# A change to a kernel

A Trainium2 kernel in Tile for eight cores. Each change is traced through the code before it is run; then its result is given, and at the end why.

## The inputs

From the reference program:

~~~python
kernel_name = 'mk_seq_preln_d1_jaxref_r4_629980'
~~~

The reference program's inputs, by name, type and shape, before any split over the cores:

~~~text
L0_attn_hidden_states: bfloat16 [4, 1024, 512]
L0_attn_q_w: bfloat16 [512, 512]
L0_attn_q_b: bfloat16 [512]
L0_attn_k_w: bfloat16 [512, 512]
L0_attn_k_b: bfloat16 [512]
L0_attn_v_w: bfloat16 [512, 512]
L0_attn_v_b: bfloat16 [512]
L0_attn_o_w: bfloat16 [512, 512]
L0_attn_o_b: bfloat16 [512]
L0_ffn_gating_w: bfloat16 [512, 8]
L0_ffn_w1: bfloat16 [8, 512, 2048]
L0_ffn_b1: bfloat16 [8, 2048]
L0_ffn_w2: bfloat16 [8, 2048, 512]
L0_ffn_b2: bfloat16 [8, 512]
~~~

## The kernel

This version passes the check below. Parts that the changes do not touch are left out, as marked.

~~~python
import concourse.bass as bass
import concourse.tile as tile
from concourse import mybir
from concourse.libnrt import PhysicalAddress
from concourse.masks import make_identity
from concourse.replica_groups import logical_to_physical_core_id
BF = mybir.dt.bfloat16
F32 = mybir.dt.float32
I32 = mybir.dt.int32
U32 = mybir.dt.uint32
ALU = mybir.AluOpType
ACT = mybir.ActivationFunctionType
AX = mybir.AxisListType
P = 128
NC = 8
ALL = [list(range(8))]
CAP = 1280
NT = CAP // P
ROUNDS = [(0, 512), (512, 896), (896, 1152), (1152, 1280)]
LAST = ROUNDS[3][0]
# ... lines 21 to 32 left out
def kernel(tc, ins, outs):
# ... lines 34 to 37 left out
    with ExitStack() as ctx:
        sb = ctx.enter_context(tc.sbuf_pool(name="sb", bufs=1))
        wk = ctx.enter_context(tc.sbuf_pool(name="wk", bufs=2))
        gp = ctx.enter_context(tc.sbuf_pool(name="gp", bufs=NT))
        at_cm = tc.sbuf_pool(name="at", bufs=1)
        at = at_cm.__enter__()
        ps = ctx.enter_context(tc.psum_pool(name="ps", bufs=6))
        ps2 = ctx.enter_context(tc.psum_pool(name="ps2", bufs=2))
        pid_v = nc.vector.partition_id()
        ctx.enter_context(tc.manual_schedule(engines={ENG.PE, ENG.DVE, ENG.Activation}))
        fin_all = sb.tile([P, 4, 8, 512], BF, name="fin_all")
        x_sb = at.tile([P, 4, 512], BF, name="x_sb")
        nc.sync.dma_start(out=x_sb[:], in_=x_in[0].rearrange("(i p) d -> p i d", p=P))
        wnat = {}
        wn_all = at.tile([P, 4, 4, 512], BF, name="wn_all")
        for n in ("k", "v", "q", "o"):
# ... lines 54 to 62 stand in the diff
        nc.sync.dma_start(out=gw[:], in_=ins["L0_ffn_gating_w"][:, :].rearrange("(c p) e -> p c e", p=P))
        b1_bf = sb.tile([P, 16], BF, name="b1_bf")
        nc.sync.dma_start(out=b1_bf[:], in_=ins["L0_ffn_b1"][0].rearrange("(m p) -> p m", p=P))
        b2_bf = sb.tile([P, 512], BF, name="b2_bf")
        nc.sync.dma_start(out=b2_bf[:], in_=ins["L0_ffn_b2"][:, :].broadcast_to([P, 512]))
        w1 = sb.tile([P, 4, 2048], BF, name="w1")
        nc.sync.dma_start(out=w1[:], in_=ins["L0_ffn_w1"][0].rearrange("(c p) h -> p c h", p=P))
        w2 = sb.tile([P, 16, 512], BF, name="w2")
        nc.sync.dma_start(out=w2[:], in_=ins["L0_ffn_w2"][0].rearrange("(c p) d -> p c d", p=P))
        ones = sb.tile([P, P], BF, name="ones")
        nc.vector.memset(ones[:], 1.0)
        neghalf = sb.tile([P, 4], F32, name="neghalf")
        nc.vector.memset(neghalf[:], -0.5)
        ident = sb.tile([P, P], BF, name="ident")
        make_identity(nc, ident[:])
        warm = ps2.tile([P, P], F32, name="warm", tag="s")
        for _ in range(48):
            nc.tensor.matmul(warm[:], lhsT=ones[:], rhs=ones[:], start=True, stop=True)
        warm_a = wk.tile([P, 4], F32, name="warm_a")
        nc.scalar.activation(out=warm_a[:], in_=neghalf[:], func=ACT.Exp)
        vaug = at.tile([P, 4, 16, 33], BF, name="vaug")
# ... lines 84 to 87 left out
        def evac(out_ap, in_ap):
            ecnt[0] += 1
            if ecnt[0] % 2:
                nc.scalar.copy(out=out_ap, in_=in_ap)
            else:
                nc.vector.tensor_copy(out=out_ap, in_=in_ap)
        def ln_stats(srcs, name):
            n = len(srcs)
            mv = wk.tile([P, n, 2], F32, name=name + "_mv")
            for k, src in enumerate(srcs):
                st = wk.tile([P, 6], F32, name=name + "_st")
                nc.vector.bn_stats(out=st[:], in_=src)
                nc.vector.bn_aggr(out=mv[:, k, :], in_=st[:])
            ve = wk.tile([P, n], F32, name=name + "_ve")
            nc.vector.tensor_scalar(out=ve[:], in0=mv[:, :, 1], scalar1=1e-5, scalar2=None, op0=ALU.add)
            rs = wk.tile([P, n], F32, name=name + "_rs")
# ... lines 104 to 106 left out
        def w_transpose(n, engines):
            wT[n] = at.tile([P, 4, 512], BF, name="wT_" + n)
            for c in range(4):
                pt = ps.tile([P, 4, P], BF, name="pt", tag="mm")
                for o in range(4):
                    nc.tensor.transpose(pt[:, o, :], wnat[n][:, o, c * P:(c + 1) * P], ident[:])
                if engines[c] == "a":
                    nc.scalar.copy(out=wT[n][:, c, :], in_=pt[:].rearrange("p a b -> p (a b)"))
                else:
                    nc.vector.tensor_copy(out=wT[n][:, c, :], in_=pt[:].rearrange("p a b -> p (a b)"))
# ... lines 117 to 137 stand in the diff
        iota_i = sb.tile([P, P], I32, name="iota_i")
        nc.gpsimd.iota(iota_i[:], pattern=[[1, P]], base=0, channel_multiplier=0)
        iota8 = sb.tile([P, 4, 8], F32, name="iota8")
        nc.gpsimd.tensor_copy(out=iota8[:], in_=iota_i[:, 0:8].unsqueeze(1).broadcast_to([P, 4, 8]))
        qb = sb.tile([P, 4], F32, name="qb")
        nc.gpsimd.tensor_copy(out=qb[:], in_=qb_bf[:])
        b1 = sb.tile([P, 16], F32, name="b1")
        nc.gpsimd.tensor_copy(out=b1[:], in_=b1_bf[:])
        notfirst = sb.tile([P, 8, 32], F32, name="notfirst")
        nc.gpsimd.memset(notfirst[:], 1.0)
        nc.gpsimd.memset(notfirst[:, :, 0:1], 0.0)
        iota_s = sb.tile([32, CAP], F32, name="iota_s")
        nc.gpsimd.iota(iota_s[:], pattern=[[1, CAP]], base=0, channel_multiplier=0, allow_small_or_imprecise_dtypes=True)
        sval = sb.tile([P, NT], F32, name="sval")
        nc.gpsimd.iota(sval[:], pattern=[[P, NT]], base=0, channel_multiplier=1, allow_small_or_imprecise_dtypes=True)
# ... lines 153 to 158 stand in the diff
            e = wk.tile([P, 512], BF, name="elu_e")
            r = wk.tile([P, 512], BF, name="elu_r")
            if bias is None:
                nc.scalar.activation(out=e[:], in_=src, func=ACT.Exp)
                nc.vector.tensor_scalar(out=r[:], in0=src, scalar1=0.0, scalar2=None, op0=ALU.max)
            else:
                nc.scalar.activation(out=e[:], in_=src, func=ACT.Exp, bias=bias)
                nc.vector.tensor_scalar(out=r[:], in0=src, scalar1=bias, scalar2=0.0, op0=ALU.add, op1=ALU.max)
            nc.vector.scalar_tensor_tensor(out=dst, in0=e[:], scalar=1.0, in1=r[:], op0=ALU.min, op1=ALU.add)
        kp = at.tile([P, 4, 512], BF, name="kp", tag="kp")
        for i in range(4):
            pk = ps.tile([P, 512], F32, name="pk", tag="mm")
            for c in range(4):
                nc.tensor.matmul(pk[:], lhsT=xnT[:, c, i * P:(i + 1) * P], rhs=wT["k"][:, c, :],
# ... lines 173 to 184 stand in the diff
            pkv = ps2.tile([32, 8, 33], F32, name="pkv", tag="s")
            for h in range(8):
                hh = g * 8 + h
                for i in range(4):
                    nc.tensor.matmul(pkv[:, h, :], lhsT=kp[:, i, hh * 32:(hh + 1) * 32], rhs=vaug[:, i, hh, :],
                                     start=(i == 0), stop=(i == 3))
            nc.vector.tensor_copy(out=kv[:, g * 264:(g + 1) * 264], in_=pkv[:].rearrange("p a b -> p (a b)"))
        kv_all = at.tile([32, 8, 16 * 33], BF, name="kv_all")
        with tc.collective(replica_groups=ALL, shared_outs=[kv_all[:]], sems=1) as cc:
            inc = cc.remote_dma_broadcast_einops(kv_all[:], kv[:], remote_sem=cc.sems[0], repeat="R p f -> S p R f")
            cc.wait_inc(cc.sems[0], inc, acquire=[kv_all[:]])
        qpT = at.tile([P, 4, 512], BF, name="qpT")
        for m in range(4):
            pq = ps.tile([P, 512], F32, name="pq", tag="mm")
            for c in range(4):
                nc.tensor.matmul(pq[:], lhsT=wT["q"][:, c, m * P:(m + 1) * P], rhs=xnT[:, c, :],
# ... lines 201 to 225 stand in the diff
        nc.vector.tensor_tensor(out=kvs[:].rearrange("p a b c -> p (a b c)").unsqueeze(1),
                                in0=kv_pair[:, bass.ds(pair, 1), 0, :],
                                in1=kv_pair[:, bass.ds(pair, 1), 1, :], op=ALU.add)
        for r in range(4):
# ... lines 230 to 243 stand in the diff
            for g in range(2):
                pn = ps.tile([P, 2, 132], F32, name="pn", tag="mm")
                for m2 in range(2):
                    m = g * 2 + m2
                    nc.tensor.matmul(pn[:, m2, :], lhsT=qpT[:, m, i * P:(i + 1) * P], rhs=bd[:, m, :], start=True, stop=True)
                nc.vector.tensor_scalar(out=z[:, 2 * g:2 * g + 2, :], in0=pn[:, :, 128:132], scalar1=1e-6, scalar2=None, op0=ALU.add)
                pa.append(pn)
            rz = wk.tile([P, 4, 4], F32, name="rz")
            nc.vector.reciprocal(out=rz[:], in_=z[:])
            an = wk.tile([P, 4, 4, 32], BF, name="an")
            for g in range(2):
                nc.vector.tensor_tensor(out=an[:, 2 * g:2 * g + 2], in0=pa[g][:, :, 0:128].rearrange("p m (r e) -> p m r e", r=4),
                                        in1=rz[:, 2 * g:2 * g + 2, :].unsqueeze(3).broadcast_to([P, 2, 4, 32]), op=ALU.mult)
            an_t[i] = an
        def s2(i):
            pt = ps.tile([P, 4, P], BF, name="pt", tag="mm")
            for m in range(4):
                nc.tensor.transpose(pt[:, m, :], an_t[i][:, m].rearrange("p r e -> p (r e)"), ident[:])
# ... lines 262 to 286 stand in the diff
                pt = ps.tile([P, 4, P], BF, name="pt", tag="mm")
# ... lines 288 to 327 stand in the diff
                cc.remote_dma_broadcast_einops(xs[h].rearrange("r p t d -> r p (t d)"),
                                               xnb[:, 2 * h:2 * h + 2, :].rearrange("p i d -> p (i d)"),
                                               remote_sem=cc.sems[2 * h], repeat="R p f -> S R p f")
                if h == 0:
                    cc.remote_dma_broadcast_einops(cum_all[:], cumT[:], remote_sem=cc.sems[1], repeat="R p f -> S p R f")
            cc.wait_inc(cc.sems[0], 16, acquire=[xs[0]])
            cc.wait_inc(cc.sems[1], 16, acquire=[cum_all[:]])
            cc.wait_inc(cc.sems[2], 16, acquire=[xs[1]])
        ptab = ps2.tile([32, 132], F32, name="ptab", tag="s")
        for c in range(8):
            nc.tensor.matmul(ptab[:, 0:128], lhsT=W1s[:, c, :], rhs=cum_all[:, c, :], start=(c == 0), stop=(c == 7))
        for c in range(8):
            nc.tensor.matmul(ptab[:, 128:129], lhsT=W2s[:, c, :], rhs=cum_all[:, c, 127:128], start=(c == 0), stop=(c == 7))
        bT = sb.tile([32, 1], F32, name="bT")
        nc.vector.tensor_copy(out=bT[:], in_=ptab[:, 128:129])
        bTi = sb.tile([32, 2], I32, name="bTi")
        nc.vector.tensor_copy(out=bTi[:, 0:1], in_=ptab[:, 128:129])
        nc.scalar.copy(out=tab[:, 0:128], in_=ptab[:, 0:128])
        eT = sb.tile([32, 1], F32, name="eT")
        nc.vector.tensor_tensor(out=eT[:], in0=bT[:], in1=ptab[:, 127:128], op=ALU.add)
        nc.vector.tensor_scalar(out=bTi[:, 1:2], in0=bTi[:, 0:1], scalar1=127, scalar2=None, op0=ALU.bitwise_and)
        nc.vector.tensor_copy(out=tab[:, 131:132], in_=bTi[:, 1:2])
        nc.vector.tensor_tensor(out=tab[:, 130:131], in0=bT[:], in1=bTi[:, 1:2], op=ALU.subtract)
# ... lines 351 to 358 stand in the diff
                                           op0=ALU.is_lt, op1=ALU.mult)
# ... lines 360 to 377 stand in the diff
        xgs = []
        for T in range(NT):
            xg = ff.tile([P, 512], BF, name=f"xg{T}")
# ... lines 381 to 386 stand in the diff
        nc.scalar.activation(out=ex[:], in_=md[:], func=ACT.Exp)
        ssum = sb.tile([P, 4], F32, name="ssum")
        nc.vector.tensor_reduce(out=ssum[:], in_=ex[:], axis=AX.X, op=ALU.add)
        rsum = sb.tile([P, 4], F32, name="rsum")
        nc.vector.reciprocal(out=rsum[:], in_=ssum[:])
        g = sb.tile([P, 4, 2], F32, name="g")
        nc.vector.tensor_tensor(out=g[:], in0=ex[:, :, 0:2], in1=rsum[:].unsqueeze(2).broadcast_to([P, 4, 2]), op=ALU.mult)
        gs = sb.tile([P, 4], F32, name="gs")
        nc.vector.tensor_reduce(out=gs[:], in_=g[:], axis=AX.X, op=ALU.add)
        nc.vector.tensor_scalar(out=gs[:], in0=gs[:], scalar1=1e-8, scalar2=None, op0=ALU.add)
# ... lines 397 to 399 left out
        nc.vector.tensor_tensor(out=wgt[:], in0=g[:], in1=gr[:].unsqueeze(2).broadcast_to([P, 4, 2]), op=ALU.mult)
        dmask = sb.tile([32, 8, 8, 4], BF, name="dmask")
        nc.vector.tensor_tensor(
            out=dmask[:],
            in0=ident[0:32, 0:32].rearrange("k (i e) -> k e i", e=8).unsqueeze(2).broadcast_to([32, 8, 8, 4]),
            in1=cum_all[:, :, 127:128].rearrange("k c o -> k o c").unsqueeze(3).broadcast_to([32, 8, 8, 4]), op=ALU.mult)
        ptot = ps2.tile([P, 256], F32, name="ptot", tag="s")
        nc.tensor.matmul(ptot[:], lhsT=ones[0:32, :], rhs=dmask[:].rearrange("k e c i -> k (e c i)"), start=True, stop=True)
        cum = sb.tile([P, 8, 32], F32, name="cum")
        nc.vector.tensor_tensor_scan(out=cum[:].rearrange("p a b -> p (a b)"), data0=notfirst[:].rearrange("p a b -> p (a b)"),
                                     data1=ptot[:], initial=0.0, op0=ALU.mult, op1=ALU.add)
        base = sb.tile([P, 8, 32], F32, name="base")
        nc.vector.tensor_tensor(out=base[:].rearrange("p a b -> p (a b)"), in0=cum[:].rearrange("p a b -> p (a b)"),
                                in1=ptot[:], op=ALU.subtract)
        ppos = ps2.tile([P, 32], F32, name="ppos", tag="s")
        nc.tensor.matmul(ppos[:], lhsT=upper[:], rhs=sel[:], start=True, stop=True)
        slo = sb.tile([P, 4, 8], F32, name="slo")
        nc.vector.tensor_copy(out=slo[:], in_=base[:, :, bass.ds(pid_v * 4, 4)].rearrange("p e i -> p i e"))
        nc.vector.tensor_tensor(out=slo[:], in0=slo[:], in1=ppos[:].rearrange("p (i e) -> p i e", e=8), op=ALU.add)
# ... lines 419 to 425 stand in the diff
        nc.vector.tensor_tensor(out=wgt[:], in0=wgt[:], in1=valid[:], op=ALU.mult)
        def yrow(dst, src, cap, nm):
            sli = sb.tile([P, 8], I32, name=nm + "sli")
            nc.vector.tensor_scalar(out=sli[:].rearrange("p (a b) -> p a b", b=2), in0=src, scalar1=cap, scalar2=None, op0=ALU.min)
            q = [sb.tile([P, 8], I32, name=f"{nm}q{j}") for j in range(4)]
            nc.vector.tensor_scalar(out=q[0][:], in0=sli[:], scalar1=127, scalar2=None, op0=ALU.bitwise_and)
            nc.vector.tensor_scalar(out=q[1][:], in0=sli[:], scalar1=7, scalar2=None, op0=ALU.logical_shift_right)
            nc.vector.tensor_scalar(out=q[2][:], in0=sli[:], scalar1=63, scalar2=None, op0=ALU.bitwise_and)
            nc.vector.tensor_scalar(out=q[3][:], in0=q[0][:], scalar1=6, scalar2=None, op0=ALU.logical_shift_right)
            f = [sb.tile([P, 8], F32, name=f"{nm}f{j}") for j in range(3)]
            nc.vector.scalar_tensor_tensor(out=f[0][:], in0=q[0][:], scalar=float(NT - 1), in1=q[1][:], op0=ALU.mult, op1=ALU.add)
            nc.vector.scalar_tensor_tensor(out=f[1][:], in0=q[2][:], scalar=2.0, in1=q[3][:], op0=ALU.mult, op1=ALU.add)
            nc.vector.scalar_tensor_tensor(out=f[1][:], in0=f[1][:], scalar=float(LAST), in1=f[0][:], op0=ALU.add, op1=ALU.subtract)
            nc.vector.tensor_scalar(out=f[2][:], in0=sli[:], scalar1=float(LAST), scalar2=None, op0=ALU.is_ge)
            nc.vector.tensor_tensor(out=f[1][:], in0=f[1][:], in1=f[2][:], op=ALU.mult)
            nc.vector.tensor_tensor(out=f[0][:], in0=f[0][:], in1=f[1][:], op=ALU.add)
            nc.vector.scalar_tensor_tensor(out=dst, in0=mif[:], scalar=float(CAP),
                                           in1=f[0][:].rearrange("p (a b) -> p a b", b=2), op0=ALU.mult, op1=ALU.add)
        scap = sb.tile([P, 1], F32, name="scap")
        nc.vector.tensor_copy(out=scap[:], in_=smax[:, bass.ds(pid_v, 1)])
        yrow(pk[:, :, 256:258], slot[:], scap[:], "a")
        yrow(pk[:, :, 260:262], slot[:], float(CAP - 1), "b")
        late = sb.tile([P, 3, 8], F32, name="late")
        for g in range(3):
            nc.vector.tensor_scalar(out=late[:, g, :], in0=cum[:, :, 8 * g + 7], scalar1=float(ROUNDS[g][1]), scalar2=None,
                                    op0=ALU.is_gt)
        flag = sb.tile([P, 1], F32, name="flag")
        nc.vector.tensor_reduce(out=flag[:], in_=late[:].rearrange("p g e -> p (g e)"), axis=AX.X, op=ALU.add)
# ... lines 454 to 536 stand in the diff
                        pa = PhysicalAddress.from_phys(_peer(arm, 0), node_id=arm.node_id_4)
                        cc.remote_dma(fin_all[:, g, 2 * me:2 * me + 2, :], fin[:], remote_sem=cc.sems[5 + g],
# ... lines 539 to 549 stand in the diff
            cc.wait_inc(cc.sems[0], 16, acquire=[X1all[:, :, :, :]])
            ps_ = pid_s % 4
            for i in range(2):
                nc.sync.dma_start(
# ... lines 554 to 560 stand in the diff
                if t < 3:
                    tr(4 + t)
                ffn2(t)
# ... lines 564 to 588 stand in the diff
                gt = []
                for k in range(2):
                    gk = gp.tile([P, 512], BF, name=f"gk{t % 2}{k}", bufs=1)
                    nc.gpsimd.indirect_dma_start(out=gk[:], out_offset=None, in_=Yr,
                                                 in_offset=bass.IndirectOffsetOnAxis(ap=rf[:, k:k + 1], axis=0))
                    gt.append(gk)
# ... lines 595 to 601 stand in the diff
~~~

## The check

Each version is built for the chip and then run in the instruction-level simulator with its race detector on. The run must end, and the outputs must be finite and agree with the reference within bounds. A version can fail by a data race, a semaphore race, a deadlock, NaN or inf, wrong values, a read of memory that it has not written, or a refusal by the build. The simulator fills memory that was never written with NaN and refuses most reads of bytes that still belong to an earlier tile. Tile gives a tile its slot at its first write; tiles of one tag take their slots in the order in which the code first writes them, while other ready work may be reordered; a deadlock over slots is found when the kernel is built. The race detector takes semaphore waits and drains, with what follows from them, as order. Queue order serves between TensorE's matmuls and transposes, except in the row-tile case below; on another engine it does not order a compute instruction's write after an earlier compute instruction's read, whatever the distance. It also counts as data races, when nothing orders them, two engines on one PSUM bank and 32-partition quadrant, reads included; two matmuls from different row tiles of one tiling mode into one bank and quadrant; and two Pool instructions in which different Q7 cores both read or both write the same 16 partitions, the cores being counted from each operand's start partition. A wait on an engine's compute instruction covers its earlier compute instructions. Most reads of SBUF or PSUM bytes last written under another tensor's name are refused, padding included.

## Change 1, to the kernel above

~~~diff
--- before.py
+++ after.py
@@ -54,9 +54,11 @@
             wnat[n] = wn_all[:, len(wnat)]
             nc.scalar.dma_start(
                 out=wnat[n], in_=ins[f"L0_attn_{n}_w"][:, :].rearrange("(o p) d -> p o d", p=P))
-        brow = at.tile([1, 3, 512], BF, name="brow")
-        for j, n in enumerate(("k", "v", "o")):
+        brow = at.tile([1, 2, 512], BF, name="brow")
+        for j, n in enumerate(("k", "o")):
             nc.sync.dma_start(out=brow[0:1, j, :], in_=ins[f"L0_attn_{n}_b"][:].unsqueeze(0))
+        vb = at.tile([P, 512], BF, name="vb")
+        nc.sync.dma_start(out=vb[:], in_=ins["L0_attn_v_b"][:].unsqueeze(0).broadcast_to([P, 512]))
         qb_bf = sb.tile([P, 4], BF, name="qb_bf")
         nc.sync.dma_start(out=qb_bf[:], in_=ins["L0_attn_q_b"][:].rearrange("(m p) -> p m", p=P))
         gw = sb.tile([P, 4, 8], BF, name="gw")
@@ -117,21 +119,22 @@
         xnT = at.tile([P, 4, 512], BF, name="xnT")
         st1 = [ln_stats([x_sb[:, i0, :], x_sb[:, i0 + 1, :]], f"ln1{i0}") for i0 in (0, 2)]
         w_transpose("k", "aaaa")
+        xns = []
         for i in range(4):
             mv, rs = st1[i // 2]
             k = i % 2
-            xn = wk.tile([P, 512], BF, name="xn")
+            xn = at.tile([P, 512], BF, name=f"xn{i}")
             nc.vector.tensor_scalar(out=xn[:], in0=x_sb[:, i, :], scalar1=mv[:, k, 0:1], scalar2=rs[:, k:k + 1],
                                     op0=ALU.subtract, op1=ALU.mult)
+            xns.append(xn)
+        for i in range(4):
             pt = ps.tile([P, 4, P], BF, name="pt", tag="mm")
             for c in range(4):
-                nc.tensor.transpose(pt[:, c, :], xn[:, c * P:(c + 1) * P], ident[:])
+                nc.tensor.transpose(pt[:, c, :], xns[i][:, c * P:(c + 1) * P], ident[:])
             if i % 2:
                 nc.vector.tensor_copy(out=xnT[:, :, i * P:(i + 1) * P], in_=pt[:])
             else:
                 nc.scalar.copy(out=xnT[:, :, i * P:(i + 1) * P], in_=pt[:])
-            if i == 1:
-                w_transpose("v", "adad")
         upper = sb.tile([P, P], BF, name="upper")
         nc.gpsimd.affine_select(out=upper[:], in_=ones[:], pattern=[[1, P]], compare_op=ALU.is_gt,
                                 fill=0.0, base=0, channel_multiplier=-1)
@@ -153,6 +156,20 @@
         smax = sb.tile([P, 8], F32, name="smax")
         for g in range(4):
             nc.gpsimd.memset(smax[:, 2 * g:2 * g + 2], float(ROUNDS[g][1] - 1))
+        tab = sb.tile([32, 132], BF, name="tab")
+        ti = sb.tile([32, 2], I32, name="ti")
+        nc.gpsimd.iota(ti[:, 0:1], pattern=[[0, 1]], base=0, channel_multiplier=1)
+        nc.vector.tensor_scalar(out=ti[:, 1:2], in0=ti[:, 0:1], scalar1=3, scalar2=None, op0=ALU.bitwise_and)
+        nc.gpsimd.tensor_copy(out=tab[:, 129:130], in_=ti[:, 1:2])
+        nc.vector.tensor_tensor(out=ti[:, 0:1], in0=ti[:, 0:1], in1=ti[:, 1:2], op=ALU.subtract)
+        nc.gpsimd.tensor_scalar(out=tab[:, 128:129], in0=ti[:, 0:1], scalar1=128.0, scalar2=None, op0=ALU.mult)
+        W1s = sb.tile([32, 8, 32], BF, name="W1s")
+        nc.gpsimd.memset(W1s[:], 0.0)
+        own_e = sb.tile([32, 4], BF, name="own_e")
+        nc.vector.tensor_copy(out=own_e[:].unsqueeze(2),
+                              in_=ident[0:32, 0:32].rearrange("k (i e) -> k i e", e=8)[:, :, bass.ds(pid_v, 1)])
+        for c in range(8):
+            nc.gpsimd.tensor_copy(out=W1s[:, c, 4 * c:4 * c + 4], in_=own_e[:])
         for g in range(4):
             nc.gpsimd.memset(fin_all[:, g], 0.0)
         def elu1(dst, src, bias=None):
@@ -173,12 +190,19 @@
                                  start=(c == 0), stop=False)
             nc.tensor.matmul(pk[:], lhsT=ones[0:1, :], rhs=brow[0:1, 0, :], start=False, stop=True)
             elu1(kp[:, i, :], pk[:])
+            if i == 0:
+                w_transpose("v", "adad")
             pv = ps.tile([P, 512], F32, name="pv", tag="mm")
             for c in range(4):
                 nc.tensor.matmul(pv[:], lhsT=xnT[:, c, i * P:(i + 1) * P], rhs=wT["v"][:, c, :],
-                                 start=(c == 0), stop=False)
-            nc.tensor.matmul(pv[:], lhsT=ones[0:1, :], rhs=brow[0:1, 1, :], start=False, stop=True)
-            nc.scalar.copy(out=vaug[:, i, :, 0:32], in_=pv[:].rearrange("p (h e) -> p h e", h=16))
+                                 start=(c == 0), stop=(c == 3))
+            nc.vector.tensor_tensor(out=vaug[:, i, :, 0:32], in0=pv[:].rearrange("p (h e) -> p h e", h=16),
+                                    in1=vb[:].rearrange("p (h e) -> p h e", h=16), op=ALU.add)
+        W2s = sb.tile([32, 8, 32], BF, name="W2s")
+        nc.vector.tensor_tensor_scan(out=W2s[:].rearrange("p a b -> p (a b)"),
+                                     data0=notfirst[0:32].rearrange("p a b -> p (a b)"),
+                                     data1=W1s[:].rearrange("p a b -> p (a b)"), initial=0.0, op0=ALU.mult, op1=ALU.add)
+        nc.vector.tensor_tensor(out=W2s[:], in0=W2s[:], in1=W1s[:], op=ALU.subtract)
         w_transpose("q", "adad")
         kv = at.tile([32, 16 * 33], BF, name="kv")
         for g in range(2):
@@ -201,25 +225,6 @@
                                  start=(c == 0), stop=(c == 3))
             elu1(qpT[:, m, :], pq[:], bias=qb[:, m:m + 1])
         w_transpose("o", "aaaa")
-        tab = sb.tile([32, 132], BF, name="tab")
-        ti = sb.tile([32, 2], I32, name="ti")
-        nc.gpsimd.iota(ti[:, 0:1], pattern=[[0, 1]], base=0, channel_multiplier=1)
-        nc.vector.tensor_scalar(out=ti[:, 1:2], in0=ti[:, 0:1], scalar1=3, scalar2=None, op0=ALU.bitwise_and)
-        nc.gpsimd.tensor_copy(out=tab[:, 129:130], in_=ti[:, 1:2])
-        nc.vector.tensor_tensor(out=ti[:, 0:1], in0=ti[:, 0:1], in1=ti[:, 1:2], op=ALU.subtract)
-        nc.gpsimd.tensor_scalar(out=tab[:, 128:129], in0=ti[:, 0:1], scalar1=128.0, scalar2=None, op0=ALU.mult)
-        W1s = sb.tile([32, 8, 32], BF, name="W1s")
-        nc.gpsimd.memset(W1s[:], 0.0)
-        own_e = sb.tile([32, 4], BF, name="own_e")
-        nc.vector.tensor_copy(out=own_e[:].unsqueeze(2),
-                              in_=ident[0:32, 0:32].rearrange("k (i e) -> k i e", e=8)[:, :, bass.ds(pid_v, 1)])
-        for c in range(8):
-            nc.gpsimd.tensor_copy(out=W1s[:, c, 4 * c:4 * c + 4], in_=own_e[:])
-        W2s = sb.tile([32, 8, 32], BF, name="W2s")
-        nc.vector.tensor_tensor_scan(out=W2s[:].rearrange("p a b -> p (a b)"),
-                                     data0=notfirst[0:32].rearrange("p a b -> p (a b)"),
-                                     data1=W1s[:].rearrange("p a b -> p (a b)"), initial=0.0, op0=ALU.mult, op1=ALU.add)
-        nc.vector.tensor_tensor(out=W2s[:], in0=W2s[:], in1=W1s[:], op=ALU.subtract)
         kvs = at.tile([32, 4, 4, 33], F32, name="kvs")
         pair = pid_v // 2
         kv_pair = kv_all[:].rearrange("p (a b) f -> p a b f", b=2)
@@ -230,14 +235,13 @@
             nc.vector.tensor_copy(out=bd[32 * r:32 * r + 32, :, 32 * r:32 * r + 32], in_=kvs[:, :, r, 0:32])
             nc.scalar.copy(out=bd[32 * r:32 * r + 32, :, 128 + r:129 + r], in_=kvs[:, :, r, 32:33])
         aT = at.tile([P, 4, 512], BF, name="aT", tag="kp")
-        x1 = at.tile([P, 4, 512], F32, name="x1")
         xnb = at.tile([P, 4, 512], BF, name="xnb")
         pk = sb.tile([P, 4, 262], I32, name="pk")
         mv2 = sb.tile([P, 4, 2], F32, name="mv2")
         rs2 = sb.tile([P, 4], F32, name="rs2")
         ve2 = sb.tile([P, 4], F32, name="ve2")
         plg = ps2.tile([P, 4, 8], F32, name="plg", tag="s")
-        an_t, lo_t = {}, {}
+        an_t, lo_t, po_t, xf_t = {}, {}, {}, {}
         def s1(i):
             z = wk.tile([P, 4, 4], F32, name="z")
             pa = []
@@ -262,25 +266,36 @@
             nc.scalar.copy(out=aT[:, :, i * P:(i + 1) * P], in_=pt[:])
         def s3(i):
             po = ps.tile([P, 512], F32, name="po", tag="mm")
-            nc.tensor.matmul(po[:], lhsT=ones[0:1, :], rhs=brow[0:1, 2, :], start=True, stop=False)
+            nc.tensor.matmul(po[:], lhsT=ones[0:1, :], rhs=brow[0:1, 1, :], start=True, stop=False)
             for m in range(4):
                 nc.tensor.matmul(po[:], lhsT=aT[:, m, i * P:(i + 1) * P], rhs=wT["o"][:, m, :],
-                                 start=False, stop=(m == 3))
-            nc.vector.tensor_tensor(out=x1[:, i, :], in0=po[:], in1=x_sb[:, i, :], op=ALU.add)
+                                 start=False, stop=False)
+            nc.tensor.matmul(po[:], lhsT=ident[:], rhs=x_sb[:, i, :], start=False, stop=True)
             st = wk.tile([P, 6], F32, name="ln2_st")
-            nc.vector.bn_stats(out=st[:], in_=x1[:, i, :])
+            nc.vector.bn_stats(out=st[:], in_=po[:])
             nc.vector.bn_aggr(out=mv2[:, i, :], in_=st[:])
             nc.vector.tensor_scalar(out=ve2[:, i:i + 1], in0=mv2[:, i, 1:2], scalar1=1e-5, scalar2=None, op0=ALU.add)
             nc.gpsimd.tensor_tensor(out=rs2[:, i:i + 1], in0=ve2[:, i:i + 1], in1=neghalf[:, 0:1], op=ALU.pow)
+            po_t[i] = po
         def s5(i):
             xf = wk.tile([P, 512], F32, name="xf")
-            nc.vector.tensor_scalar(out=xf[:], in0=x1[:, i, :], scalar1=mv2[:, i, 0:1], scalar2=rs2[:, i:i + 1],
+            nc.vector.tensor_scalar(out=xf[:], in0=po_t[i][:], scalar1=mv2[:, i, 0:1], scalar2=rs2[:, i:i + 1],
                                     op0=ALU.subtract, op1=ALU.mult)
             nc.scalar.copy(out=xnb[:, i, :], in_=xf[:])
+            nc.scalar.copy(out=pk[:].bitcast(BF)[:, i, 0:512], in_=po_t[i][:])
+            xf_t[i] = xf
+        def s5b(i):
             lo = wk.tile([P, 512], BF, name="lo")
-            eng = nc.gpsimd if i < 2 else nc.vector
-            eng.tensor_tensor(out=lo[:], in0=xf[:], in1=xnb[:, i, :], op=ALU.subtract)
+            nc.vector.tensor_tensor(out=lo[:], in0=xf_t[i][:], in1=xnb[:, i, :], op=ALU.subtract)
             lo_t[i] = lo
+        lg = sb.tile([P, 4, 8], F32, name="lg")
+        mx = sb.tile([P, 4, 8], F32, name="mx")
+        mi = sb.tile([P, 4, 8], U32, name="mi")
+        def route(i):
+            if i >= 0:
+                nc.vector.tensor_copy(out=lg[:, i, :], in_=plg[:, i, :])
+                nc.vector.max(out=mx[:, i, :], in_=lg[:, i, :])
+                nc.vector.max_index(out=mi[:, i, :], in_max=mx[:, i, :], in_values=lg[:, i, :])
         def s6(i):
             hT_ = []
             for nm, src in (("hi", xnb[:, i, :]), ("lo", lo_t[i][:])):
@@ -288,40 +303,34 @@
                 for c in range(4):
                     nc.tensor.transpose(pt[:, c, :], src[:, c * P:(c + 1) * P], ident[:])
                 tt = wk.tile([P, 4, P], BF, name="gT_" + nm)
-                if nm == "hi" or i < 2:
+                if nm == "hi":
                     nc.scalar.copy(out=tt[:], in_=pt[:])
                 else:
                     nc.vector.tensor_copy(out=tt[:], in_=pt[:])
                 hT_.append(tt)
+            route(i - 1)
             k = 0
             for tt in hT_:
                 for c in range(4):
                     nc.tensor.matmul(plg[:, i, :], lhsT=tt[:, c, :], rhs=gw[:, c, :], start=(k == 0), stop=(k == 7))
                     k += 1
         Xall = nc.dram_tensor("Xall", [8, P, 4, 512], BF)
-        s1(0); s1(1); s2(0); s1(2); s2(1); s3(0); s1(3); s2(2); s3(1); s2(3); s3(2); s5(0); s5(1); s3(3)
-        s5(2); s5(3); s6(0); s6(1); s6(2); s6(3)
-        lg = sb.tile([P, 4, 8], F32, name="lg")
-        nc.vector.tensor_copy(out=lg[:], in_=plg[:])
-        mx = sb.tile([P, 4, 8], F32, name="mx")
-        mi = sb.tile([P, 4, 8], U32, name="mi")
-        for i in range(4):
-            nc.vector.max(out=mx[:, i, :], in_=lg[:, i, :])
-            nc.vector.max_index(out=mi[:, i, :], in_max=mx[:, i, :], in_values=lg[:, i, :])
+        s1(0); s1(1); s2(0); s1(2); s2(1); s3(0); s1(3); s2(2); s3(1); s5(0); s2(3); s3(2); s5b(0); s5(1); s3(3)
+        s5b(1); s5(2); s6(0); s5b(2); s5(3); s6(1); s5b(3); s6(2); s6(3)
+        route(3)
         mif = sb.tile([P, 4, 2], F32, name="mif")
         nc.vector.tensor_copy(out=mif[:], in_=mi[:, :, 0:2])
-        oh = [sb.tile([P, 4, 8], F32, name=f"oh{k}") for k in range(2)]
-        for k in range(2):
-            nc.vector.tensor_tensor(out=oh[k][:], in0=iota8[:], in1=mif[:, :, k:k + 1].broadcast_to([P, 4, 8]),
-                                    op=ALU.is_equal)
+        ohb = sb.tile([P, 2, 4, 8], F32, name="ohb")
+        nc.vector.tensor_tensor(out=ohb[:], in0=iota8[:].unsqueeze(1).broadcast_to([P, 2, 4, 8]),
+                                in1=mif[:].rearrange("p i k -> p k i").unsqueeze(3).broadcast_to([P, 2, 4, 8]), op=ALU.is_equal)
+        oh = [ohb[:, 0], ohb[:, 1]]
         sel = sb.tile([P, 32], BF, name="sel")
-        nc.vector.tensor_tensor(out=sel[:].rearrange("p (i e) -> p i e", i=4), in0=oh[0][:], in1=oh[1][:], op=ALU.add)
+        nc.vector.tensor_tensor(out=sel[:].rearrange("p (i e) -> p i e", i=4), in0=oh[0], in1=oh[1], op=ALU.add)
         pst = ps2.tile([32, P], BF, name="pst", tag="s")
         nc.tensor.transpose(pst[:], sel[:], ident[:])
         cumT = sb.tile([32, P], BF, name="cumT")
         nc.vector.tensor_tensor_scan(out=cumT[:], data0=ones[0:32, :], data1=pst[:], initial=0.0, op0=ALU.mult, op1=ALU.add)
         cum_all = sb.tile([32, 8, P], BF, name="cum_all")
-        nc.scalar.copy(out=pk[:].bitcast(BF)[:, :, 0:512], in_=x1[:])
         xs = [Xall[:, :, 2 * h:2 * h + 2, :] for h in range(2)]
         with tc.collective(replica_groups=ALL, shared_outs=[*xs, cum_all[:]], sems=3) as cc:
             for h in range(2):
@@ -351,8 +360,10 @@
         ohT = sb.tile([32, CAP], BF, name="ohT")
         geT = sb.tile([32, CAP], BF, name="geT")
         grow = sb.tile([P, NT], I32, name="grow")
-        for t0, t1 in ((0, 3), (3, 6), (6, 9), (9, 10)):
-            n = t1 - t0
+        IG = ((0, 3), (3, 6), (6, 9), (9, 10))
+        pxs = {}
+        def idx1(q):
+            t0, t1 = IG[q]
             cs = slice(t0 * P, t1 * P)
             nc.vector.tensor_scalar(out=geT[:, cs], in0=iota_s[:, cs], scalar1=bT[:], scalar2=None, op0=ALU.is_ge)
             nc.vector.scalar_tensor_tensor(out=ohT[:, cs], in0=iota_s[:, cs], scalar=eT[:], in1=geT[:, cs],
@@ -360,18 +371,24 @@
             px = ps.tile([P, 3, 132], F32, name="px", tag="mm")
             for t in range(t0, t1):
                 nc.tensor.matmul(px[:, t - t0, :], lhsT=ohT[:, t * P:(t + 1) * P], rhs=tab[:], start=True, stop=True)
+            pxs[q] = px
+        def idx2(q):
+            t0, t1 = IG[q]
+            n = t1 - t0
+            px = pxs[q]
             rr = wk.tile([P, 3], F32, name="rr")
             nc.vector.tensor_reduce(out=rr[:, 0:n], in_=px[:, 0:n, 130:132], axis=AX.X, op=ALU.add)
-            nc.vector.tensor_tensor(out=rr[:, 0:n], in0=sval[:, t0:t1], in1=rr[:, 0:n], op=ALU.subtract)
             f = wk.tile([P, 3], F32, name="fr")
             nc.vector.tensor_reduce(out=f[:, 0:n], in_=px[:, 0:n, 128:130], axis=AX.X, op=ALU.add)
+            nc.vector.tensor_tensor(out=rr[:, 0:n], in0=sval[:, t0:t1], in1=rr[:, 0:n], op=ALU.subtract)
             cn = wk.tile([P, 3], F32, name="cn")
-            junk = wk.tile([P, P], BF, name="junk")
             for j in range(n):
+                junk = wk.tile([P, P], BF, name="junk")
                 nc.vector.tensor_scalar(out=junk[:], in0=px[:, j, 0:128], scalar1=rr[:, j:j + 1], scalar2=0.0,
                                         op0=ALU.is_le, op1=ALU.add, accum_out=cn[:, j:j + 1])
             nc.vector.scalar_tensor_tensor(out=f[:, 0:n], in0=cn[:, 0:n], scalar=4.0, in1=f[:, 0:n], op0=ALU.mult, op1=ALU.add)
             nc.vector.tensor_scalar(out=grow[:, t0:t1], in0=f[:, 0:n], scalar1=4095.0, scalar2=None, op0=ALU.min)
+        idx1(0); idx1(1); idx2(0); idx1(2); idx2(1); idx1(3); idx2(2); idx2(3)
         at_cm.__exit__(None, None, None)
         ff = ctx.enter_context(tc.sbuf_pool(name="ff", bufs=1, reuse_waits="tile"))
         Xr = Xall[:, :, :, :].rearrange("r p t d -> (r p t) d")
@@ -381,6 +398,50 @@
             nc.gpsimd.indirect_dma_start(out=xg[:], out_offset=None, in_=Xr,
                                          in_offset=bass.IndirectOffsetOnAxis(ap=grow[:, T:T + 1], axis=0))
             xgs.append(xg)
+        xT = ff.tile([P, 4, CAP], BF, name="xT")
+        hT = ff.tile([P, 16, CAP], BF, name="hT")
+        y = ff.tile([P, NT, 512], BF, name="y")
+        X1all = nc.dram_tensor("X1all", [8, P, 4, 262], I32)
+        Y = nc.dram_tensor("Yall", [8, CAP, 512], BF)
+        Yr = Y[:, :, :].rearrange("r s d -> (r s) d")
+        YA = Y[:, 0:LAST, :].rearrange("r (p t) d -> r p t d", t=NT - 1)
+        YB = Y[:, LAST:CAP, :].rearrange("r (q h) d -> r q (h d)", h=2)
+        of = out[:, :, :].rearrange("b s d -> (b s) d").rearrange("(g j p) d -> p g j d", p=P, j=8)
+        pc = ff.tile([P, 4, 2, 260], I32, name="pc")
+        rowc = sb.tile([P, 4, 2, 2], I32, name="rowc")
+        wc = sb.tile([P, 4, 2, 2], F32, name="wc")
+        ylast = ff.tile([64, 2, 512], BF, name="ylast")
+        pid_s = nc.sync.partition_id()
+        def tr(T):
+            pt = ps.tile([P, 4, P], BF, name="pt", tag="mm")
+            for d in range(4):
+                nc.tensor.transpose(pt[:, d, :], xgs[T][:, d * P:(d + 1) * P], ident[:])
+            evac(xT[:, :, T * P:(T + 1) * P], pt[:])
+        def ffn1(n0, n1, only=""):
+            n = n1 - n0
+            for hc in range(16):
+                ph = ps.tile([P, 512], F32, name="ph", tag="mm")
+                for d in range(4):
+                    nc.tensor.matmul(ph[:, 0:n], lhsT=w1[:, d, hc * P:(hc + 1) * P], rhs=xT[:, d, n0:n1],
+                                     start=(d == 0), stop=(d == 3))
+                if hc % 2 or only == "a":
+                    nc.scalar.activation(out=hT[:, hc, n0:n1], in_=ph[:, 0:n], func=ACT.Relu, bias=b1[:, hc:hc + 1])
+                else:
+                    nc.vector.tensor_scalar(out=hT[:, hc, n0:n1], in0=ph[:, 0:n], scalar1=b1[:, hc:hc + 1], scalar2=0.0,
+                                            op0=ALU.add, op1=ALU.max)
+        def ffn2(t):
+            py = ps.tile([P, 512], F32, name="py", tag="mm")
+            if t == NT - 1:
+                nc.tensor.matmul(py[:], lhsT=ones[0:1, :], rhs=b2_bf[0:1, :], start=True, stop=False)
+            for hc in range(16):
+                nc.tensor.matmul(py[:], lhsT=hT[:, hc, t * P:(t + 1) * P], rhs=w2[:, hc, :],
+                                 start=(hc == 0 and t < NT - 1), stop=(hc == 15))
+            if t < NT - 1:
+                nc.vector.tensor_tensor(out=y[:, t, :], in0=py[:], in1=b2_bf[:], op=ALU.add)
+            else:
+                nc.vector.tensor_copy(out=ylast[:, 0, :], in_=py[0:64, :])
+                nc.scalar.copy(out=ylast[:, 1, :], in_=py[64:128, :])
+        tr(0); ffn1(0, P, "a"); tr(1); ffn1(P, 2 * P, "a")
         md = sb.tile([P, 4, 8], F32, name="md")
         nc.vector.tensor_tensor(out=md[:], in0=mx[:], in1=mx[:, :, 0:1].broadcast_to([P, 4, 8]), op=ALU.subtract)
         ex = sb.tile([P, 4, 8], F32, name="ex")
@@ -419,7 +480,7 @@
         slot = sb.tile([P, 4, 2], F32, name="slot")
         for k in range(2):
             tmp = sb.tile([P, 4, 8], F32, name=f"sltmp{k}")
-            nc.vector.tensor_tensor(out=tmp[:], in0=slo[:], in1=oh[k][:], op=ALU.mult)
+            nc.vector.tensor_tensor(out=tmp[:], in0=slo[:], in1=oh[k], op=ALU.mult)
             nc.vector.tensor_reduce(out=slot[:, :, k], in_=tmp[:], axis=AX.X, op=ALU.add)
         valid = sb.tile([P, 4, 2], F32, name="valid")
         nc.vector.tensor_scalar(out=valid[:], in0=slot[:], scalar1=float(CAP), scalar2=None, op0=ALU.is_lt)
@@ -454,83 +515,43 @@
         flag_i = sb.tile([P, 1], I32, name="flag_i")
         nc.vector.tensor_copy(out=flag_i[:], in_=flag[:])
         nc.vector.tensor_copy(out=pk[:].bitcast(F32)[:, :, 258:260], in_=wgt[:])
-        xT = ff.tile([P, 4, CAP], BF, name="xT")
-        hT = ff.tile([P, 16, CAP], BF, name="hT")
-        y = ff.tile([P, NT, 512], BF, name="y")
-        X1all = nc.dram_tensor("X1all", [8, P, 4, 262], I32)
-        Y = nc.dram_tensor("Yall", [8, CAP, 512], BF)
-        Yr = Y[:, :, :].rearrange("r s d -> (r s) d")
-        YA = Y[:, 0:LAST, :].rearrange("r (p t) d -> r p t d", t=NT - 1)
-        YB = Y[:, LAST:CAP, :].rearrange("r (q h) d -> r q (h d)", h=2)
-        of = out[:, :, :].rearrange("b s d -> (b s) d").rearrange("(g j p) d -> p g j d", p=P, j=8)
-        pc = ff.tile([P, 4, 2, 260], I32, name="pc")
-        rowc = sb.tile([P, 4, 2, 2], I32, name="rowc")
-        wc = sb.tile([P, 4, 2, 2], F32, name="wc")
-        ylast = ff.tile([64, 2, 512], BF, name="ylast")
-        pid_s = nc.sync.partition_id()
-        def tr(T):
-            pt = ps.tile([P, 4, P], BF, name="pt", tag="mm")
-            for d in range(4):
-                nc.tensor.transpose(pt[:, d, :], xgs[T][:, d * P:(d + 1) * P], ident[:])
-            evac(xT[:, :, T * P:(T + 1) * P], pt[:])
-        def ffn1(n0, n1):
-            n = n1 - n0
-            for hc in range(16):
-                ph = ps.tile([P, 512], F32, name="ph", tag="mm")
-                for d in range(4):
-                    nc.tensor.matmul(ph[:, 0:n], lhsT=w1[:, d, hc * P:(hc + 1) * P], rhs=xT[:, d, n0:n1],
-                                     start=(d == 0), stop=(d == 3))
-                if hc % 2:
-                    nc.scalar.activation(out=hT[:, hc, n0:n1], in_=ph[:, 0:n], func=ACT.Relu, bias=b1[:, hc:hc + 1])
-                else:
-                    nc.vector.tensor_scalar(out=hT[:, hc, n0:n1], in0=ph[:, 0:n], scalar1=b1[:, hc:hc + 1], scalar2=0.0,
-                                            op0=ALU.add, op1=ALU.max)
-        def ffn2(t):
-            py = ps.tile([P, 512], F32, name="py", tag="mm")
-            if t == NT - 1:
-                nc.tensor.matmul(py[:], lhsT=ones[0:1, :], rhs=b2_bf[0:1, :], start=True, stop=False)
-            for hc in range(16):
-                nc.tensor.matmul(py[:], lhsT=hT[:, hc, t * P:(t + 1) * P], rhs=w2[:, hc, :],
-                                 start=(hc == 0 and t < NT - 1), stop=(hc == 15))
-            if t < NT - 1:
-                nc.vector.tensor_tensor(out=y[:, t, :], in0=py[:], in1=b2_bf[:], op=ALU.add)
-            else:
-                nc.vector.tensor_copy(out=ylast[:, 0, :], in_=py[0:64, :])
-                nc.scalar.copy(out=ylast[:, 1, :], in_=py[64:128, :])
-        with tc.collective(replica_groups=ALL, shared_outs=[X1all[:, :, :, :], Y[:, :, :], fin_all[:]], sems=9) as cc:
+        with tc.collective(replica_groups=ALL, shared_outs=[X1all[:, :, :, :], Y[:, :, :], fin_all[:]], sems=10) as cc:
             def send_y(g):
                 t0, t1 = ROUNDS[g][0] // P, ROUNDS[g][1] // P
                 if g < 3:
                     cc.remote_dma_broadcast_einops(YA[:, :, t0:t1, :].rearrange("r p t d -> r p (t d)"),
                                                    y[:, t0:t1, :].rearrange("p t d -> p (t d)"),
-                                                   remote_sem=cc.sems[1 + g], repeat="R p f -> S R p f")
+                                                   remote_sem=cc.sems[1 + g], repeat="R p f -> S R p f",
+                                                   local_sem=cc.sems[9])
                 else:
                     cc.remote_dma_broadcast_einops(YB, ylast[:].rearrange("p t d -> p (t d)"),
-                                                   remote_sem=cc.sems[1 + g], repeat="R p f -> S R p f")
+                                                   remote_sem=cc.sems[1 + g], repeat="R p f -> S R p f",
+                                                   local_sem=cc.sems[9])
             def wait_y(g):
                 t0, t1 = ROUNDS[g][0] // P, ROUNDS[g][1] // P
                 cc.wait_inc(cc.sems[1 + g], 16, acquire=[YA[:, :, t0:t1, :] if g < 3 else YB])
-            gts = {}
-            last_gather = [None]
+            gts, fins = {}, {}
             def unpack():
                 nc.gpsimd.tensor_copy(out=rowc[:], in_=pc[:, :, :, 256:258])
                 nc.gpsimd.tensor_copy(out=wc[:], in_=pc[:].bitcast(F32)[:, :, :, 258:260])
-            def gather(g):
-                for i in range(2):
-                    for k in range(2):
-                        gk = gp.tile([P, 512], BF, name=f"gk{i}{k}", bufs=1)
-                        last_gather[0] = nc.gpsimd.indirect_dma_start(
-                            out=gk[:], out_offset=None, in_=Yr,
-                            in_offset=bass.IndirectOffsetOnAxis(ap=rowc[:, g, i, k:k + 1], axis=0))
-                        gts[g, i, k] = gk
-            def combine(g):
-                fin = gp.tile([P, 2, 512], BF, name="fin", bufs=2)
-                for i in range(2):
+            def gather(g, which=((0, 0), (0, 1), (1, 0), (1, 1))):
+                for i, k in which:
+                    gk = gp.tile([P, 512], BF, name=f"gk{i}{k}", bufs=1)
+                    nc.gpsimd.indirect_dma_start(out=gk[:], out_offset=None, in_=Yr,
+                                                 in_offset=bass.IndirectOffsetOnAxis(ap=rowc[:, g, i, k:k + 1], axis=0))
+                    gts[g, i, k] = gk
+            def combine(g, rows=(0, 1)):
+                if 0 in rows:
+                    fins[g] = gp.tile([P, 2, 512], BF, name="fin", bufs=2)
+                fin = fins[g]
+                for i in rows:
                     acc = gp.tile([P, 512], F32, name="acc", bufs=2)
                     nc.vector.scalar_tensor_tensor(out=acc[:], in0=gts[g, i, 0][:], scalar=wc[:, g, i, 0:1],
                                                    in1=pc[:].bitcast(BF)[:, g, i, 0:512], op0=ALU.mult, op1=ALU.add)
                     nc.vector.scalar_tensor_tensor(out=fin[:, i, :], in0=gts[g, i, 1][:], scalar=wc[:, g, i, 1:2], in1=acc[:],
                                                    op0=ALU.mult, op1=ALU.add)
+            def send_fin(g):
+                fin = fins[g]
                 for arm in tc.SwitchCoreId([ENG.Pool], n=128):
                     me = arm.logical % NC
                     if me < 4:
@@ -539,11 +560,9 @@
                                       pid=pa.pnc, routing_id=pa.rid, dma_engine_mask=0xFFFF)
                     if me == 0:
                         cc.wait_inc(cc.sems[5 + g], 64, acquire=[fin_all[:, g]])
-            def store(g, after=None):
-                st = nc.sync.dma_start(out=of[:, g, :, :], in_=fin_all[:, g])
-                if after is not None:
-                    tc.add_manual_dep(st.ins, after.ins.name, mybir.DependencyInfo(
-                        mybir.DependencyClass.Sync, mybir.DependencyReason.DATA), reason="the last gather goes first")
+            def store(g):
+                for j in range(8):
+                    nc.sync.dma_start(out=of[:, g, j, :], in_=fin_all[:, g, j])
             cc.remote_dma_broadcast_einops(X1all[:, :, :, :].rearrange("r p i f -> r p (i f)"),
                                            pk[:].rearrange("p i f -> p (i f)"),
                                            remote_sem=cc.sems[0], repeat="R p f -> S R p f")
@@ -554,7 +573,7 @@
                     out=pc[:, :, i, :].unsqueeze(1).unsqueeze(1),
                     in_=X1all[:, :, :, :].rearrange("(g h) p (u i) f -> p h u i g f", h=2, i=2)[
                         :, bass.ds(ps_ // 2, 1), bass.ds(ps_ % 2, 1), i, :, 0:260])
-            for T in range(4):
+            for T in (2, 3):
                 tr(T)
                 ffn1(T * P, (T + 1) * P)
             for t in range(4):
@@ -564,25 +583,28 @@
             send_y(0); wait_y(0)
             ffn1(512, 896)
             unpack(); gather(0)
-            for t in range(4, 7):
-                if t < 6:
-                    tr(3 + t)
-                ffn2(t)
+            tr(7); ffn2(4)
+            combine(0); send_fin(0); store(0)
+            tr(8); ffn2(5); ffn2(6)
             send_y(1); wait_y(1)
-            combine(0); store(0)
             ffn1(896, 1152)
             gather(1)
-            tr(9)
-            ffn2(7); ffn2(8)
+            tr(9); ffn2(7)
+            combine(1); send_fin(1); store(1)
+            ffn2(8)
             send_y(2); wait_y(2)
-            combine(1); store(1)
             ffn1(1152, 1280)
             ffn2(9)
             send_y(3); gather(2); wait_y(3)
-            combine(2); gather(3); store(2, last_gather[0]); combine(3); store(3)
+            combine(2)
+            gather(3, ((0, 0),)); send_fin(2); gather(3, ((0, 1), (1, 0), (1, 1)))
+            combine(3); send_fin(3)
+            store(2); store(3)
+            cc.wait_inc(cc.sems[9], 4 * nc.gpsimd.remote_dma_broadcast_local_sem_inc,
+                        acquire_for_writing=[y[:], ylast[:]], block_collective=True)
         with tc.If(nc.values_load(flag_i[0:1, 0:1], engines=[ENG.Pool, ENG.DVE, ENG.SP], min_val=0, max_val=24) != 0):
             for t in range(32):
-                pf = gp.tile([P, 262], I32, name="pf", bufs=2)
+                pf = gp.tile([P, 262], I32, name="pf", bufs=1)
                 nc.sync.dma_start(out=pf[:], in_=X1all[t // 4, :, t % 4, :])
                 rf = gp.tile([P, 2], I32, name="rf", bufs=2)
                 nc.gpsimd.tensor_copy(out=rf[:], in_=pf[:, 260:262])
@@ -595,7 +617,7 @@
                 acc = gp.tile([P, 512], F32, name="acc", bufs=2)
                 nc.vector.scalar_tensor_tensor(out=acc[:], in0=gt[0][:], scalar=pf[:].bitcast(F32)[:, 258:259],
                                                in1=pf[:].bitcast(BF)[:, 0:512], op0=ALU.mult, op1=ALU.add)
-                fin = gp.tile([P, 512], BF, name="finf", bufs=2)
+                fin = gp.tile([P, 512], BF, name="finf", bufs=1)
                 nc.vector.scalar_tensor_tensor(out=fin[:], in0=gt[1][:], scalar=pf[:].bitcast(F32)[:, 259:260], in1=acc[:],
                                                op0=ALU.mult, op1=ALU.add)
                 nc.sync.dma_start(out=of[:, t // 8, t % 8, :], in_=fin[:])
~~~

### Trace

1. The hunks in order.
- `brow` loses its v row; `vb` [P,512] is loaded by a broadcast DMA.
- `xn` goes from `wk` to four `at` tiles, `xn0` to `xn3`. The v transposes move after k's first `elu1`.
- `tab`, `ti`, `W1s` and `own_e` are built earlier; `W2s` moves after the kp/v loop.
- The v bias becomes a DVE add into `vaug`.
- `x1` goes; the residual enters `po` through `ident`; `po_t`, `xf_t`, `s5b` and `route` appear.
- `oh` becomes two views of `ohb`. The index loop splits into `idx1` and `idx2`.
- The FFN definitions move up, and two FFN blocks run early with `only="a"`.
- The last collective has 10 semaphores, `local_sem` on the y sends, separate `send_fin`, and eight DMAs per `store`. `pf` and `finf` drop to one buffer.

2. The bias rows. `brow` is [1,2,512], with j=0 for k and j=1 for o. The k matmul reads `brow[0:1, 0, :]` and `s3` reads `brow[0:1, 1, :]`: both correct. pv now has `stop=(c == 3)`, and the add takes `pv` from PSUM and `vb` from SBUF, one PSUM tensor input, which the Trainium skill's PSUM page permits. The shape is [P,16,32] on all three operands. `vb` is filled on 128 partitions before use.

3. Are `xn` tiles and `wT["v"]` written before reading? All four `xns[i]` are written by DVE, then PE transposes them in order. `w_transpose("v", ...)` stands at i=0 before the first `pv` matmul, so trips 0 to 3 find it written.

4. Early table code. `W1s` needs `own_e` (DVE, from `ident`) and then eight Pool copies; `W2s` on DVE comes later in program order and reads `notfirst`, memset above. DVE waits on Pool for `ti`, and Pool waits on DVE for `ti[:, 1:2]`: each edge points backward in code order, so no cycle. Pool operands all start at partition 0, so each core keeps its own 16 partitions. `tab` columns 128 and 129 come here, 0:128, 130 and 131 after `ptab`; all 132 are written before `idx1`.

5. Can `po`, now held until `s5`, exhaust the six "mm" slots? Count tiles in code order: s1(0) 1,2; s1(1) 3,4; s2(0) 5; s1(2) 6,7; s2(1) 8; po0 9; s1(3) 10,11; s2(2) 12; po1 13; s5(0) ends po0; s2(3) 14; po2 15; s5(1) ends po1; po3 16; s5(2) ends po2; s6(0) 17,18; s5(3) ends po3; s6(1) 19,20. Tile 15 wants a free slot: 9's last reader s5(0) is already issued. Tile 19 wants one too: 13's last reader s5(1) is earlier. So do tiles 21 and 22: the last readers of 15 and 16, s5(2), s5(3), are earlier. No engine stands in front of a release it needs.

6. The `wk` pairs. xf2 needs xf0, read last in `s5b(0)`, before `s5(2)`. xf3 needs xf1, ended at `s5b(1)`. lo2 needs lo0, ended by `s6(0)`, which precedes `s5b(2)`; lo3 needs lo1, ended by `s6(1)`, before `s5b(3)`. an2 follows s2(0), an3 follows s2(1). All pair off.

7. Two engines on one bank of `po`: PE writes, DVE reads in `bn_stats` and for `xf`, ACT copies it into `pk`. The first ACT copy takes `xf`, so ACT has waited for DVE's read before its second copy touches `po`. Is an ACT read against a later PE write ordered? That is the slot release. The sum is right: bias starts, four matmuls add, `ident` with `x_sb` adds the bf16 x as fp32, only the first with start.

8. `plg` is now read between groups. In `s6(i)`, `route(i - 1)` reads columns i-1 on DVE after that group stopped, and PE then writes columns i with start. The clear hits bits, not data, and group i-1 needs no more adds. Tile orders same-tensor bank accesses between engines, so the read and the next matmul do not meet. `route(-1)` is skipped; `route(3)` closes the last row.

9. `ohb`: out [P,2,4,8], in0 `iota8` repeated over k, in1 `mif` with k step 1, i step 2, e step 0: three free dims, as `dmask` already uses on this instruction. `oh[k]` is an AP, and both printed users drop `[:]`.

10. Index groups. `idx1(0..3)` hold at most two or three `px`; each is 3·132·4 = 1584 bytes, one bank. `idx2(q)` always follows its `idx1(q)`. `rr` is reduced, then subtracted from `sval`, as before; `cn` columns 0..n-1 are all written.

11. `pk` words 0 to 255 now come from four ACT copies, trips i=0..3, before the send; words 256 to 261 come from `yrow` and `wgt`. All 262 are written.

12. Early FFN: tr(0), ffn1(0,128), tr(1), ffn1(128,256), then T=2,3 inside the collective. The loop does tr(4), tr(5), tr(6); ffn1(512,896) reads them. tr(7), tr(8) precede ffn1(896,1152), tr(9) precedes ffn1(1152,1280). DVE may stall at tr(1) for `xg1`, whose gather needs `grow`, issued earlier on DVE. No cycle. `ff` reuses `at` space, but every printed `at` access stands earlier.

13. The final collective's Pool order: send_y(0), wait, gather(0), send_fin(0), send_y(1), and so on. Core 0 blocks in send_fin(0) for 64 = 4·16 from cores 0..3; each of those sends after gather(0), which needs `X1all` and y round 0 from everyone, both sent already. The same for g=1. At the end DVE runs ffn2(9) before combine(2), so send_y(3) is not behind combine. gather(3)'s `gk00` needs combine(2)'s read, earlier. `fin` for g=2 reuses g=0's buffer after send_fin(0). Semaphores: 0, 1..4, 5..8, 9: ten, matching `sems=10`.

14. `cc.sems[9]`: four sends, and the only wait asks for `4 * ...local_sem_inc`, so no partial count is consumed and different increments cannot satisfy an earlier wait. Rounds write disjoint parts of `y`, and nothing printed rewrites `y` after its send. The Trainium skill does not say how the helper treats `local_sem`; the printed lines are consistent.

15. `store` reads `fin_all[:, g, j]` after that group's `send_fin`, eight slices covering j=0..7. With one `pf` or `finf` buffer, trip t+1 waits for trip t's readers, all earlier.

16. Space: `at` loses 8 KiB for `x1` and 1 KiB of `brow`, gains 4 KiB plus 1 KiB; `wk` and `gp` shrink. The total falls.

17. Weighing: no fault was found. The riskiest new access is the long-held `po` read by DVE and ACT; the ordering in `s5`, with `xnb` copied from `xf` before `po` is copied, closes it. The residual doubt is the local-semaphore wait. A pass is forecast.

Verdict before the run: it passes the check (chance of passing: 77 in 100).

### Result

The version passed the check.

## Why change 1 passed

A near version failed with a semaphore race:

~~~text
concourse.bass_interp.WorkerRaceCondition: Worker process crashed during simulation: 1 (exit code 1), 2 (exit code 1), 3 (exit code 1), 4 (exit code 1), 5 (exit code 1), 7 (exit code 1), 8 (exit code 1)
Worker 1 raised bass_rust.SemaphoreRace: Pool (I-2512) waits for semaphore $104 collective_3_88 >= 32, which can be met by Pool (I-1636) (incremented it to 32) and also by Pool (I-2284) (incremented it to 80): on hardware the wait may pass after either.
(The other workers' errors are in this exception's `raised`, and on stderr.)
~~~

From that version to this one:

~~~diff
--- before.py
+++ after.py
@@ -601,8 +601,6 @@
             combine(3); send_fin(3)
             store(2); store(3)
-            for g in range(4):
-                src = y[:, ROUNDS[g][0] // P:ROUNDS[g][1] // P, :] if g < 3 else ylast[:]
-                cc.wait_inc(cc.sems[9], nc.gpsimd.remote_dma_broadcast_local_sem_inc, acquire_for_writing=[src],
-                            block_collective=True)
+            cc.wait_inc(cc.sems[9], 4 * nc.gpsimd.remote_dma_broadcast_local_sem_inc,
+                        acquire_for_writing=[y[:], ylast[:]], block_collective=True)
         with tc.If(nc.values_load(flag_i[0:1, 0:1], engines=[ENG.Pool, ENG.DVE, ENG.SP], min_val=0, max_val=24) != 0):
             for t in range(32):
~~~

The change gives all four `send_y` broadcasts one completion semaphore through `local_sem=cc.sems[9]`. That is the place most easily broken, because nothing orders the four sends' increments against one another. The line that keeps it right is the single wait for `4 * nc.gpsimd.remote_dma_broadcast_local_sem_inc`: the full total is reached only when every send has given its whole count, so no subset of increments can meet it.

The near version waited once per round, after all four sends were issued, each time for one send's share. Its message shows a Pool wait for `collective_3_88 >= 32`, which Pool (I-1636) can meet by raising the count to 32 and Pool (I-2284) by raising it to 80. The wait is likely the first round's, and I-2284 likely a later send.

The message shows the deciding rule at work: a wait must not be satisfiable by an increment it does not count, unless that increment is ordered after the wait or after the increments it counts. The Trainium skill's DMA page gives the chip side: DMAs in flight on one semaphore can fill an earlier DMA's count before its data lands. `acquire_for_writing=[y[:], ylast[:]]` then guards both sources together.

The trace in hindsight. The forecast was right. Step 14 decided it: four sends, one wait for all of it, "so no partial count is consumed".

Step 13 is false in "Core 0 blocks in send_fin(0) for 64": that `cc.wait_inc` lacks `block_collective`, so it executes nothing, and later accesses to `fin_all[:, g]` on that core wait. Step 10's "at most two or three `px`" is loose rather than false: by the call order at most two are live.

The result settles the doubt step 17 left on the local-semaphore wait, in the simulator only. Steps 5 and 7 lean on Tile's slot release for ordering, which the run bears out without showing the pairs.

To carry over. When several sends in flight are given one shared completion semaphore, check that every wait on it asks for the total of all sends issued before it, unless the increments it leaves out are ordered after those it counts; without that order, a wait for one send's share can be met by another's increments.
